# A change to a kernel

A Trainium2 kernel in Tile for eight cores. Each change is traced through the code before it is run; then its result is given, and at the end why.

## The inputs

From the reference program:

~~~python
kernel_name = 'mk_xattn_ffn_d2_seqx_r2_bf557c'
~~~

The reference program's inputs, by name, type and shape, before any split over the cores:

~~~text
x: bfloat16 [2, 2048, 512]
ctx_1024: bfloat16 [2, 128, 512]
mask_1xSxS2_ff0: bfloat16 [1, 2048, 128]
L0_xattn_kernel_q: bfloat16 [1, 1, 512, 512]
L0_xattn_kernel_k: bfloat16 [1, 1, 512, 512]
L0_xattn_kernel_v: bfloat16 [1, 1, 512, 512]
L0_xattn_bias_q: bfloat16 [512]
L0_xattn_bias_k: bfloat16 [512]
L0_xattn_bias_v: bfloat16 [512]
L0_ffn_weight: bfloat16 [512, 512]
L0_ffn_bias: bfloat16 [512]
L1_xattn_W: bfloat16 [512, 1024]
L1_xattn_b: bfloat16 [512]
L1_ffn_Wg: bfloat16 [512, 16]
L1_ffn_bg: bfloat16 [16]
L1_ffn_w1: bfloat16 [16, 512, 512]
L1_ffn_b1: bfloat16 [16, 1]
L1_ffn_w2: bfloat16 [16, 512, 512]
L1_ffn_b2: bfloat16 [16, 1]
L1_ffn_w3: bfloat16 [16, 512, 512]
L1_ffn_b3: bfloat16 [16, 1]
~~~

## The kernel

This version passes the check below. Parts that the changes do not touch are left out, as marked.

~~~python
import contextlib
# ... lines 2 to 7 stand in the diff
F16 = mybir.dt.float16
I32 = mybir.dt.int32
U16 = mybir.dt.uint16
U32 = mybir.dt.uint32
A = mybir.AluOpType
ACT = mybir.ActivationFunctionType
X = mybir.AxisListType.X
G8 = [list(range(8))]
D = 512
# ... lines 17 to 24 stand in the diff
    spec = {
        "x": ("core_a", q, None),
        "ctx_1024": ("core_a", None, None),
        "mask_1xSxS2_ff0": (None, q, None),
    }
    spec["L0_ffn_weight"] = (e8, None)
    for n in ("w1", "w2", "w3"):
        spec["L1_ffn_" + n] = (e8, None, None)
    for n in ("b1", "b2", "b3"):
        spec["L1_ffn_" + n] = (e8, None)
    return spec
def _consts():
    p = np.arange(128)
    r, a, g = p // 16, (p // 8) % 2, p % 8
    b, r4 = r // 4, r % 4
    row = b * 2 + a
    parts = {}
    parts["O"] = (row[:, None] == row[None, :]) * 1.0
    parts["maskg"] = (g[:, None] == np.arange(8)[None, :]) * 1.0
# ... lines 44 to 69 stand in the diff
    off, o = {}, 0
    cols = []
    for k, v in parts.items():
        v = np.asarray(v, np.float32)
        off[k] = (o, v.shape[1])
        o += v.shape[1]
        cols.append(v)
    return np.ascontiguousarray(np.concatenate(cols, 1)), off
def _pconsts():
    t = np.zeros((8, 128, 34), np.float32)
    for c in range(8):
        for a in range(2):
            t[c, :, a * 16 + 2 * c + a] = 1.0
        t[c, :, 32] = -512.0 * c
    return t
def kernel(tc, ins, outs):
    nc = tc.nc
    v, s, g, pe, sy = nc.vector, nc.scalar, nc.gpsimd, nc.tensor, nc.sync
    out = outs[0]
    cn, coff = _consts()
    ctab = nc.inline_tensor(cn, name="ctab")
    itab = nc.inline_tensor(np.eye(128, dtype=np.float32), name="itab")
    ptab = nc.inline_tensor(_pconsts(), name="ptab")
    pid = sy.partition_id()
    with (
        tc.sbuf_pool(name="w", bufs=1) as W,
        tc.sbuf_pool(name="t2", bufs=2) as T2,
        tc.sbuf_pool(name="t4", bufs=4) as T4,
        tc.sbuf_pool(name="j2", bufs=2) as J2,
        tc.psum_pool(name="mm", bufs=4) as PM,
        tc.psum_pool(name="tr", bufs=2) as PT,
        tc.psum_pool(name="sm", bufs=2) as PS,
        tc.tile_pool(name="dr", bufs=1, space=bass.MemoryType.DRAM) as DP,
    ):
        estk = contextlib.ExitStack()
        EP = estk.enter_context(tc.sbuf_pool(name="early", bufs=1))
        def mm():
            return PM.tile([128, 512], F32, name="mmt", tag="mm")
        def trp(dt):
            return PT.tile([128, 512], dt, name="trt", tag="tr")
        def sm(n):
            return PS.tile([128, n], F32, name="smt", tag="sm")
        ident0 = W.tile([128, 128], F32, name="ident0")
        sy.dma_start(out=ident0[:], in_=itab[:])
        xt = []
        for t in range(NT):
            xx = EP.tile([128, D], BF, name=f"xt{t}")
            sy.dma_start(out=xx[:], in_=ins["x"][0, t * 128:(t + 1) * 128, :])
            xt.append(xx)
        def ldw(name, ap, eng, P=None):
            t = (P or EP).tile([128, 4, 512], BF, name=name)
            eng.dma_start(out=t[:], in_=ap)
            return t
        wq = ldw("wq", ins["L0_xattn_kernel_q"][0, 0].rearrange("(c p) e -> p c e", p=128), s)
        wfs = EP.tile([128, 256], BF, name="wfs")
        for h in range(2):
            sy.dma_start(out=wfs[h * 64:(h + 1) * 64, :], in_=ins["L0_ffn_weight"][:, h * 256:(h + 1) * 256])
        ctx = EP.tile([128, D], BF, name="ctx")
        sy.dma_start(out=ctx[:], in_=ins["ctx_1024"][0])
        bqk = W.tile([128, 2, 4], BF, name="bqk")
        sy.dma_start(out=bqk[:, 0], in_=ins["L0_xattn_bias_q"][:].rearrange("(c p) -> p c", p=128))
        sy.dma_start(out=bqk[:, 1], in_=ins["L0_xattn_bias_k"][:].rearrange("(c p) -> p c", p=128))
        rows = W.tile([1, 3, 512], BF, name="rows")
        sy.dma_start(out=rows[:, 0], in_=ins["L0_xattn_bias_v"][:].unsqueeze(0))
        wk = ldw("wk", ins["L0_xattn_kernel_k"][0, 0].rearrange("(c p) e -> p c e", p=128), s)
        msk = EP.tile([128, NT, 128], BF, name="msk")
        sy.dma_start(out=msk[:], in_=ins["mask_1xSxS2_ff0"][0].rearrange("(t p) k -> p t k", p=128))
        wv = ldw("wv", ins["L0_xattn_kernel_v"][0, 0].rearrange("(c p) e -> p c e", p=128), s)
        sy.dma_start(out=rows[:, 1], in_=ins["L0_ffn_bias"][:].unsqueeze(0))
        sy.dma_start(out=rows[:, 2], in_=ins["L1_xattn_b"][:].unsqueeze(0))
        wx1 = ldw("wx1", ins["L1_xattn_W"][:, 0:512].rearrange("(c p) d -> p c d", p=128), sy)
        wx2 = ldw("wx2", ins["L1_xattn_W"][:, 512:1024].rearrange("(c p) d -> p c d", p=128), sy)
        wg = W.tile([128, 4, 16], BF, name="wg")
        sy.dma_start(out=wg[:], in_=ins["L1_ffn_Wg"][:].rearrange("(c p) e -> p c e", p=128))
        bgt = W.tile([128, 1], BF, name="bgt")
        sy.dma_start(out=bgt[:], in_=ins["L1_ffn_bg"][:].unsqueeze(1).unsqueeze(1).broadcast_to([16, 8, 1]))
        C = W.tile([128, cn.shape[1]], F32, name="C")
        sy.dma_start(out=C[:], in_=ctab[:])
        PC = W.tile([128, 34], F32, name="PC")
        sy.dma_start(out=PC[:], in_=ptab[bass.ds(pid, 1)].rearrange("o p f -> p (o f)"))
        eb = W.tile([128, 6], BF, name="eb")
        for i, n in enumerate(("b1", "b2", "b3")):
            sy.dma_start(out=eb[:, 2 * i:2 * i + 2], in_=ins["L1_ffn_" + n][:].rearrange("e o -> o e").broadcast_to([128, 2]))
        ew = []
        for a in range(2):
            ew.append([ldw(f"e{a}{n}", ins["L1_ffn_" + n][a].rearrange("(c p) o -> p c o", p=128), sy, W)
                       for n in ("w1", "w2", "w3")])
        def c(name):
            o, n = coff[name]
            return C[:, o:o + n]
        identf = ident0[:]
        identb = W.tile([128, 128], BF, name="identb")
# ... lines 162 to 164 left out
        onesb = W.tile([1, 128], BF, name="onesb")
# ... lines 166 to 172 left out
        KS = float(1.0 / np.sqrt(512.0))
        n1 = []
        for t in range(NT):
# ... lines 176 to 181 left out
            s.activation(sd[:], mv[:, 1:2], ACT.Sqrt, bias=epst[:])
            v.reciprocal(rstd[:], sd[:])
            nt = EP.tile([128, D], F32R, name=f"n1_{t}", tag=f"A{t}")
            v.tensor_scalar(nt[:], xt[t][:], mv[:, 0:1], rstd[:], A.subtract, A.mult)
            n1.append(nt)
        n1T = []
        for cb in range(4):
            ps = trp(F32R)
            for t in range(NT):
                pe.transpose(ps[:, t * 128:(t + 1) * 128], n1[t][:, cb * 128:(cb + 1) * 128], identr[:])
            nt = EP.tile([128, 512], F32R, name=f"n1T{cb}", tag=f"B{cb}")
            s.copy(nt[:], ps[:])
            n1T.append(nt)
        wqr = []
        for cb in range(4):
            wt = EP.tile([128, 512], F32R, name=f"wqr{cb}", tag=f"D{cb}")
            if cb % 2:
                s.copy(wt[:], wq[:, cb])
            else:
                v.tensor_copy(wt[:], wq[:, cb])
            wqr.append(wt)
# ... lines 203 to 206 left out
        v.tensor_reduce(bm[:], d3, X, A.max, apply_absolute_value=True)
        xs = EP.tile([128, NB], F32, name="xsw")
        v.tensor_scalar(xs[:], bm[:], 1.0 / 7.5, 1e-30, A.mult, A.max)
        inv = EP.tile([128, NB], F32, name="invw")
        v.reciprocal(inv[:], xs[:])
        yw = EP.tile([128, NB, 32], F32, name="yw")
        v.tensor_tensor(yw[:], d3, inv[:].unsqueeze(2).broadcast_to([128, NB, 32]), A.mult)
        cw = EP.tile([128, NB, 32], F32, name="cw")
        s.activation(cw[:], yw[:], ACT.Abs)
        v.tensor_scalar(cw[:], cw[:], 1.0, MAGIC, A.max, A.mult)
        v.tensor_tensor(yw[:], cw[:], yw[:], A.subtract)
        v.tensor_tensor(yw[:], cw[:], yw[:], A.subtract)
        wd = EP.tile([128, 256], F32R, name="wd")
        v.tensor_tensor(wd[:].rearrange("p (b k) -> p b k", k=32), yw[:], xs[:].unsqueeze(2).broadcast_to([128, NB, 32]), A.mult)
# ... lines 221 to 224 left out
        s.copy(wdm[:], pw[:])
        wdA = EP.tile([128, 8, 256], F32R, name="wdA")
        with tc.collective(replica_groups=G8, shared_outs=[wdA[:]], sems=1, stream="a") as cc:
            inc = cc.remote_dma_broadcast_einops(wdA[:], wdm[:], remote_sem=cc.sems[0], repeat="R p f -> S p R f")
            cc.wait_inc(cc.sems[0], inc, acquire=[wdA[:]])
# ... lines 230 to 235 left out
        v.tensor_scalar(bqf[:, 1], bqk[:, 1], KS, None, A.mult)
        ctxT = EP.tile([128, 4, 128], BF, name="ctxT")
        ps = PT.tile([128, 512], BF, name="trb", tag="tr")
        for cb in range(4):
            pe.transpose(ps[:, cb * 128:(cb + 1) * 128], ctx[:, cb * 128:(cb + 1) * 128], identb[:])
        v.tensor_copy(ctxT[:].rearrange("p c k -> p (c k)"), ps[:])
        qT = []
        for e in range(4):
            pq = mm()
            for cb in range(4):
                pe.matmul(pq[:], wqr[cb][:, e * 128:(e + 1) * 128], n1T[cb][:], start=cb == 0, stop=cb == 3)
            qt = EP.tile([128, 512], F32R, name=f"qT{e}", tag=f"C{e}")
            s.activation(qt[:], pq[:], ACT.Relu, bias=bqf[:, 0, e:e + 1])
            qT.append(qt)
        kT = EP.tile([128, 4, 128], F32R, name="kT")
        for eb_ in range(4):
            pk = sm(128)
            for cb in range(4):
                pe.matmul(pk[:], wk[:, cb, eb_ * 128:(eb_ + 1) * 128], ctxT[:, cb], start=cb == 0, stop=cb == 3)
            s.activation(kT[:, eb_], pk[:], ACT.Relu, bias=bqf[:, 1, eb_:eb_ + 1], scale=KS)
        psc = mm()
# ... lines 257 to 259 left out
        ps = PT.tile([128, 512], BF, name="trb", tag="tr")
        for t in range(NT):
            pe.transpose(ps[:, t * 128:(t + 1) * 128], msk[:, t], identb[:])
        v.tensor_copy(mT[:], ps[:])
        sT = EP.tile([128, 512], F32R, name="sT")
        v.scalar_tensor_tensor(sT[:], psc[:], 0.0, mT[:], A.max, A.add)
        vr = EP.tile([128, 512], F32R, name="vr")
        pv = mm()
        for cb in range(4):
            pe.matmul(pv[:], ctxT[:, cb], wv[:, cb], start=cb == 0, stop=False)
        pe.matmul(pv[:], onesb[:], rows[:, 0], start=False, stop=True)
        s.activation(vr[:], pv[:], ACT.Relu)
        xr = W.tile([128, NT, 512], F32, name="xr")
        rowt = W.tile([128, NT, ROW], U16, name="rowt")
        lg = W.tile([128, 512], F32, name="lg")
        vT = W.tile([128, 8, NT, 2], F32, name="vT")
        x1, dd, n3, n4 = {}, {}, {}, {}
        rs1, nme, ssq = {}, {}, {}
        def lnstats(key, t, src, acc):
            nm = T4.tile([128, 1], F32, name="nmean" + key)
            v.tensor_scalar(nm[:], acc[:], -1.0 / 512.0, None, A.mult)
            nme[key, t] = nm
        def lnvar(key, t, src, junk):
            sq = T4.tile([128, 1], F32, name="ssq" + key)
            s.activation(junk, src, ACT.Square, bias=nme[key, t][:], accum_out=sq[:])
            va = T4.tile([128, 1], F32, name="var" + key)
            s.activation(va[:], sq[:], ACT.Sqrt, bias=epst[:], scale=1.0 / 512.0)
            rs = T4.tile([128, 1], F32, name="rs" + key)
            v.reciprocal(rs[:], va[:])
            rs1[key, t] = rs
        for t in range(NT):
            pa = mm()
            pe.matmul(pa[:], sT[:, t * 128:(t + 1) * 128], vr[:], start=True, stop=True)
            x1[t] = EP.tile([128, 512], F32, name=f"x1_{t}")
            acc = T4.tile([128, 1], F32, name="acc1")
            v.scalar_tensor_tensor(x1[t][:], pa[:], 0.0, xt[t][:], A.max, A.add, accum_out=acc[:])
            lnstats("1", t, x1[t][:], acc)
        for t in range(NT):
            dd[t] = EP.tile([128, 512], F32, name=f"d_{t}")
            v.tensor_scalar(dd[t][:], x1[t][:], nme["1", t][:], None, A.add)
            jk = J2.tile([128, 512], BF, name="junkb")
            lnvar("1", t, x1[t][:], jk[:])
        bms, xss, ys_, ccs, xds = {}, {}, {}, {}, {}
        for t in range(NT):
            bm = T4.tile([128, 16], F32, name="bm")
            d3 = dd[t][:].rearrange("p (b k) -> p b k", k=32)
            v.tensor_reduce(bm[:], d3, X, A.max, apply_absolute_value=True)
            xs = T4.tile([128, 16], F32, name="xs")
            v.tensor_scalar(xs[:], bm[:], rs1["1", t][:], 1.0 / 7.5, A.mult, A.mult)
            v.tensor_scalar(xs[:], xs[:], 1e-30, None, A.max)
            inv = T4.tile([128, 16], F32, name="inv")
            v.reciprocal(inv[:], xs[:])
            v.tensor_scalar(inv[:], inv[:], rs1["1", t][:], None, A.mult)
            y = EP.tile([128, 16, 32], F32, name=f"y_{t}", tag=f"E{t}")
            v.tensor_tensor(y[:], d3, inv[:].unsqueeze(2).broadcast_to([128, 16, 32]), A.mult)
            cc_ = EP.tile([128, 16, 32], F32, name=f"cc_{t}", tag=f"F{t}")
            s.activation(cc_[:], y[:], ACT.Abs)
            xss[t], ys_[t], ccs[t] = xs, y, cc_
        for t in range(NT):
            y, cc_ = ys_[t], ccs[t]
            v.tensor_scalar(cc_[:], cc_[:], 1.0, MAGIC, A.max, A.mult)
            g.tensor_tensor(y[:], cc_[:], y[:], A.subtract)
            v.tensor_tensor(y[:], cc_[:], y[:], A.subtract)
            xd = EP.tile([128, 512], F32R, name=f"xd_{t}", tag=f"A{t}")
            g.tensor_tensor(xd[:].rearrange("p (b k) -> p b k", k=32), y[:],
                            xss[t][:].unsqueeze(2).broadcast_to([128, 16, 32]), A.mult)
            xds[t] = xd
        w1T, w2T = [], []
        for src, dst, tg in ((wx1, w1T, "H"), (wx2, w2T, "G")):
            for cb in range(4):
                ps = PT.tile([128, 512], BF, name="trb", tag="tr")
                for o in range(4):
                    pe.transpose(ps[:, o * 128:(o + 1) * 128], src[:, o, cb * 128:(cb + 1) * 128], identb[:])
                wt = EP.tile([128, 512], F32R, name=f"wxT{len(dst)}{tg}", tag=f"{tg}{cb}")
                s.copy(wt[:], ps[:])
                dst.append(wt)
        cm = W.tile([128, 4], F32, name="cm")
        v.tensor_reduce(cm[:], ctxT[:], X, A.add)
        cmb = EP.tile([128, 4, 2], F32R, name="cmb")
        v.tensor_scalar(cmb[:], cm[:].unsqueeze(2).broadcast_to([128, 4, 2]), 1.0 / 128.0, None, A.mult)
        pb = PS.tile([2, 512], F32, name="pbx", tag="sm")
        for cb in range(4):
            pe.matmul(pb[:], cmb[:, cb], w2T[cb][:], start=cb == 0, stop=False)
        pe.matmul(pb[:], onesb[:, 0:2], rows[:, 2], start=False, stop=True)
        bxh = W.tile([2, 512], F32R, name="bxh")
# ... lines 345 to 350 stand in the diff
        v.tensor_copy(bgf[:], bgt[:])
        ebf = W.tile([128, 6], F32, name="ebf")
        v.tensor_copy(ebf[:], eb[:])
        neg2 = W.tile([2, 128], F32R, name="neg2")
        v.tensor_scalar(neg2[:], onesf[:], -1.0, None, A.mult)
        x2 = {}
        for t in range(NT):
            ps = trp(F32R)
            for cb in range(4):
                pe.transpose(ps[:, cb * 128:(cb + 1) * 128], xds[t][:, cb * 128:(cb + 1) * 128], identr[:])
            xdT = EP.tile([128, 4, 128], F32R, name=f"xdT_{t}", tag=f"B{t}")
            s.copy(xdT[:].rearrange("p c k -> p (c k)"), ps[:])
            pf = mm()
            pe.matmul(pf[:], onesb[:], rows[:, 1], start=True, stop=False)
            for cb in range(4):
                pe.matmul(pf[:], xdT[:, cb], wdT(cb), start=False, stop=cb == 3)
            x2[t] = EP.tile([128, 512], F32, name=f"x2_{t}", tag=f"d_{t}")
            acc = T4.tile([128, 1], F32, name="acc2")
            v.scalar_tensor_tensor(x2[t][:], pf[:], 0.0, x1[t][:], A.add, A.add, accum_out=acc[:])
            lnstats("2", t, x2[t][:], acc)
            jk = J2.tile([128, 512], BF, name="junkb")
            lnvar("2", t, x2[t][:], jk[:])
        for t in range(NT):
            n3[t] = EP.tile([128, 512], F32R, name=f"n3_{t}", tag=f"C{t}")
            v.tensor_scalar(n3[t][:], x2[t][:], nme["2", t][:], rs1["2", t][:], A.add, A.mult)
            ps = trp(F32R)
            for cb in range(4):
                pe.transpose(ps[:, cb * 128:(cb + 1) * 128], n3[t][:, cb * 128:(cb + 1) * 128], identr[:])
            n3T = EP.tile([128, 4, 128], F32R, name=f"n3T_{t}", tag=f"D{t}")
            s.copy(n3T[:].rearrange("p c k -> p (c k)"), ps[:])
            px = mm()
            pe.matmul(px[:], neg2[:], bx2[:], start=True, stop=False)
            for cb in range(4):
                pe.matmul(px[:], n3T[:, cb], w1T[cb][:], start=False, stop=cb == 3)
            acc = T4.tile([128, 1], F32, name="acc3")
            v.scalar_tensor_tensor(xr[:, t], px[:], 0.0, x2[t][:], A.add, A.add, accum_out=acc[:])
            lnstats("3", t, xr[:, t], acc)
            jk = J2.tile([128, 512], BF, name="junkb")
            lnvar("3", t, xr[:, t], jk[:])
        for t in range(NT):
            n4[t] = EP.tile([128, 512], F32, name=f"n4_{t}", tag=f"E{t}")
            v.tensor_scalar(n4[t][:], xr[:, t], nme["3", t][:], rs1["3", t][:], A.add, A.mult)
            ps = trp(F32)
            for cb in range(4):
                pe.transpose(ps[:, cb * 128:(cb + 1) * 128], n4[t][:, cb * 128:(cb + 1) * 128], identf)
            n4T = EP.tile([128, 4, 128], F32, name=f"n4T_{t}", tag=f"F{t}")
            s.copy(n4T[:].rearrange("p c k -> p (c k)"), ps[:])
            pl = sm(128)
            for cb in range(4):
                pe.matmul(pl[:], wgr[:, cb].rearrange("p e g -> p (e g)"), n4T[:, cb], start=cb == 0, stop=cb == 3)
            s.activation(lg[:, t * 128:(t + 1) * 128], pl[:], ACT.Identity, bias=bgf[:])
            pl2 = sm(128)
            pe.transpose(pl2[:], lg[:, t * 128:(t + 1) * 128], identf)
            lsrc = pl2[:].rearrange("p (e g) -> p e g", g=8)[:, :, 0]
            v.tensor_copy(rowt[:, t, 512:544].bitcast(F32), lsrc)
            v.tensor_copy(vT[:, :, t, :], lsrc.rearrange("p (s a) -> p s a", a=2))
            g.tensor_copy(rowt[:, t, 0:512].bitcast(BF), n4[t][:])
        estk.close()
        lstk = contextlib.ExitStack()
        L = lstk.enter_context(tc.sbuf_pool(name="late", bufs=1, reuse_waits="tile"))
# ... lines 411 to 431 stand in the diff
        pst = sm(8)
        pe.matmul(pst[:], c("O"), strep[:].rearrange("p a b -> p (a b)"), start=True, stop=True)
# ... lines 434 to 617 stand in the diff
~~~

## The check

Each version is built for the chip and then run in the instruction-level simulator with its race detector on. The run must end, and the outputs must be finite and agree with the reference within bounds. A version can fail by a data race, a semaphore race, a deadlock, NaN or inf, wrong values, a read of memory that it has not written, or a refusal by the build. The simulator fills memory that was never written with NaN and refuses most reads of bytes that still belong to an earlier tile. Tile gives a tile its slot at its first write; tiles of one tag take their slots in the order in which the code first writes them, while other ready work may be reordered; a deadlock over slots is found when the kernel is built. The race detector takes semaphore waits and drains, with what follows from them, as order. Queue order serves between TensorE's matmuls and transposes, except in the row-tile case below; on another engine it does not order a compute instruction's write after an earlier compute instruction's read, whatever the distance. It also counts as data races, when nothing orders them, two engines on one PSUM bank and 32-partition quadrant, reads included; two matmuls from different row tiles of one tiling mode into one bank and quadrant; and two Pool instructions in which different Q7 cores both read or both write the same 16 partitions, the cores being counted from each operand's start partition. A wait on an engine's compute instruction covers its earlier compute instructions. Most reads of SBUF or PSUM bytes last written under another tensor's name are refused, padding included.

## Change 1, to the kernel above

~~~diff
--- before.py
+++ after.py
@@ -2,6 +2,7 @@
 import numpy as np
 import concourse.bass as bass
 from concourse import mybir
+from concourse.libnrt import PhysicalAddress, get_dma_mask_from_physical, logical_to_physical_core_id
 F32 = mybir.dt.float32
 F32R = mybir.dt.float32r
 BF = mybir.dt.bfloat16
@@ -17,8 +18,7 @@
 NT = 4
 RS = 2048.0
 ROW = D + 32
-NITER = 7
-NG = 8
+NITER = 5
 def input_shard_spec():
     q = ("core_b", "hbm")
     e8 = ("core_a", "core_b", "hbm")
@@ -44,26 +44,22 @@
     parts["maskr"] = ((r4[:, None] == np.arange(4)[None, :]) & (g == 0)[:, None]) * 1.0
     parts["rowsel"] = ((row[:, None] == np.arange(4)[None, :]) & ((g == 0) & (r4 == 0))[:, None]) * 1.0
     parts["rowsum"] = ((row[:, None] == np.arange(4)[None, :]) & (g == 0)[:, None]) * 1.0
-    parts["g1"] = (g[:, None] + 1.0)
-    parts["wk"] = np.tile((9.0 ** -(np.arange(NITER) + 1))[None, :], (128, 1))
-    parts["gk"] = (g[:, None] + 1.0) * (9.0 ** -(np.arange(NITER) + 1))[None, :]
+    ks = 17.0 ** -(np.arange(NITER) + 1)
+    stp = np.zeros((128, 4, NITER))
+    stp[:, 0] = ks
+    stp[:, 1] = (2 * g[:, None] + 1) * ks
+    stp[:, 2] = -(2 * g[:, None] + 2) * ks
+    stp[:, 3] = -ks
+    parts["steps"] = stp.reshape(128, 4 * NITER)
+    parts["need"] = np.tile(np.repeat([127.5, -1793.0], 8)[None, :], (128, 1))
     parts["ones"] = np.ones((128, 128))
     parts["U"] = (p[:, None] < p[None, :]) * 1.0
     parts["iota16"] = np.tile(np.arange(16)[None, :], (128, 1))
     parts["iota8"] = np.tile(np.arange(8)[None, :], (128, 1))
-    parts["pidx"] = p[:, None] * 1.0
-    parts["tilei"] = np.tile(np.repeat(np.arange(16), 8)[None, :], (128, 1))
-    j = np.arange(128)
-    E = np.zeros((128, 2, 128))
-    for a_ in range(2):
-        for h in range(16):
-            E[a_ * 16 + h, a_] = (j // 8) == h
-    parts["E"] = E.reshape(128, 256)
-    wm = np.zeros((128, 2, 8))
-    for l in range(8):
-        wm[:, 0, l] = (p % 8 == l) * 128.0
-        wm[:, 1, l] = (p % 8 == l) * 1.0
-    parts["wmask"] = wm.reshape(128, 16)
+    parts["tok"] = np.arange(16)[None, :] * 128.0 + p[:, None]
+    parts["blk"] = ((p[:, None] // 16) == np.repeat(np.arange(4), 8)[None, :]) * 1.0
+    parts["E"] = ((p[:, None] % 16) == (np.arange(128) // 8)[None, :]) * 1.0
+    parts["wmask"] = ((p[:, None] % 8) == np.arange(8)[None, :]) * 1.0
     parts["base4"] = np.tile(np.array([0, 0, RS, RS])[None, :], (128, 1))
     parts["reset"] = np.tile((np.arange(64) % 16 != 0)[None, :] * 1.0, (128, 1))
     parts["iota512"] = np.tile(np.arange(512)[None, :], (128, 1))
@@ -345,6 +341,16 @@
         s.copy(bxh[:], pb[:])
         bx2 = W.tile([2, 512], F32R, name="bx2")
         v.scalar_tensor_tensor(bx2[:], bxh[:], identf[0:2, 1:2], pb[:], A.mult, A.subtract)
+        Oh = W.tile([128, 128], F16, name="Oh")
+        g.tensor_copy(Oh[:], c("O"))
+        Uh = W.tile([128, 128], F16, name="Uh")
+        g.tensor_copy(Uh[:], c("U"))
+        Eh = W.tile([64, 128], F16, name="Eh")
+        g.tensor_copy(Eh[:], c("E")[0:64, :])
+        tokh = W.tile([128, 16], F16, name="tokh")
+        g.tensor_copy(tokh[:], c("tok"))
+        io16 = W.tile([128, 512], F16, name="io16")
+        g.tensor_copy(io16[:], c("iota512"))
         wgr = W.tile([128, 4, 16, 8], F32, name="wgr")
         v.tensor_copy(wgr[:], wg[:].unsqueeze(3).broadcast_to([128, 4, 16, 8]))
         bgf = W.tile([128, 1], F32, name="bgf")
@@ -411,21 +417,20 @@
         lgA = W.tile([128, 512], F32, name="lgA")
         vA = W.tile([128, 8, NT * 2], F32, name="vA")
         tab = DP.tile([4096, ROW], U16, name="tab")
-        with tc.collective(replica_groups=G8, shared_outs=[lgA[:], vA[:]], sems=2, stream="a") as cc:
+        with tc.collective(replica_groups=G8, shared_outs=[lgA[:], vA[:], tab[:]], sems=3, stream="a") as cc:
             inc = cc.remote_dma_broadcast_einops(lgA[:], lg[:], remote_sem=cc.sems[0], rearrange="R (S q) f -> S (R q) f")
             inc2 = cc.remote_dma_broadcast_einops(vA[:], vT[:].rearrange("p s t a -> p s (t a)"), remote_sem=cc.sems[1],
                                                   rearrange="R p S f -> S p R f")
+            inc3 = cc.remote_dma_broadcast_einops(tab[:].rearrange("(r t p) f -> p r t f", r=8, p=128), rowt[:],
+                                                  remote_sem=cc.sems[2], repeat="R p t f -> S p R t f")
             cc.wait_inc(cc.sems[0], inc, acquire=[lgA[:]])
             cc.wait_inc(cc.sems[1], inc2, acquire=[vA[:]])
-        with tc.collective(replica_groups=G8, shared_outs=[tab[:]], sems=1, stream="b") as cc:
-            inc = cc.remote_dma_broadcast_einops(tab[:].rearrange("(r t p) f -> p r t f", r=8, p=128), rowt[:],
-                                                 remote_sem=cc.sems[0], repeat="R p t f -> S p R t f")
-            cc.wait_inc(cc.sems[0], inc, acquire=[tab[:]])
-        Oh = W.tile([128, 128], F16, name="Oh")
-        v.tensor_copy(Oh[:], c("O"))
+            cc.wait_inc(cc.sems[2], inc3, acquire=[tab[:]])
+        cmx = W.tile([128, 32], F32, name="cmx")
+        v.tensor_reduce(cmx[:], lgA[:].rearrange("p (k u) -> p k u", u=16), X, A.max)
         st = W.tile([128, 2], F32, name="st")
-        v.tensor_reduce(st[:, 0:1], lgA[:], X, A.max)
-        v.tensor_reduce(st[:, 1:2], lgA[:], X, A.min)
+        v.tensor_reduce(st[:, 0:1], cmx[:], X, A.max)
+        v.tensor_reduce(st[:, 1:2], cmx[:], X, A.min)
         strep = W.tile([128, 2, 4], F32, name="strep")
         for i in range(2):
             v.tensor_scalar(strep[:, i], c("maskr"), st[:, i:i + 1], None, A.mult)
@@ -434,184 +439,212 @@
         gm = W.tile([128, 2], F32, name="gm")
         v.tensor_reduce(gm[:, 0:1], pst[:, 0:4], X, A.max)
         v.tensor_reduce(gm[:, 1:2], pst[:, 4:8], X, A.min)
-        wd0 = W.tile([128, 1], F32, name="wd0")
-        v.tensor_tensor(wd0[:], gm[:, 0:1], gm[:, 1:2], A.subtract)
-        wks = W.tile([128, NITER], F32, name="wks")
-        v.tensor_scalar(wks[:], c("wk"), wd0[:], None, A.mult)
-        gks = W.tile([128, NITER], F32, name="gks")
-        v.tensor_scalar(gks[:], c("gk"), wd0[:], None, A.mult)
-        lo = gm[:, 1:2]
-        for k in range(NITER):
-            thr = T2.tile([128, 1], F32, name="thr")
-            v.tensor_tensor(thr[:], lo, gks[:, k:k + 1], A.add)
-            junk = T2.tile([128, 512], BF, name="junk")
-            cnt = T2.tile([128, 1], F32, name="cnt")
-            v.tensor_scalar(junk[:], lgA[:], thr[:], None, A.is_ge, A.add, accum_out=cnt[:])
-            ch = T2.tile([128, 8], F16, name="ch")
-            v.tensor_scalar(ch[:], c("maskg"), cnt[:], None, A.mult)
-            pc = sm(8)
-            pe.matmul(pc[:], Oh[:], ch[:], start=True, stop=True)
-            gej = T2.tile([128, 8], F32, name="gej")
-            m = T2.tile([128, 1], F32, name="mcnt")
-            v.tensor_scalar(gej[:], pc[:], 127.5, None, A.is_ge, A.add, accum_out=m[:])
-            lo2 = T2.tile([128, 1], F32, name="lo2")
-            v.scalar_tensor_tensor(lo2[:], m[:], wks[:, k:k + 1], lo, A.mult, A.add)
-            lo = lo2[:]
+        wid = W.tile([128, 1], F32, name="wid")
+        v.tensor_tensor(wid[:], gm[:, 0:1], gm[:, 1:2], A.subtract)
+        sc = W.tile([128, 4, NITER], F32, name="sc")
+        v.tensor_scalar(sc[:].rearrange("p a k -> p (a k)"), c("steps"), wid[:], None, A.mult)
         ngm = W.tile([128, 1], F32, name="ngm")
         v.tensor_scalar(ngm[:], gm[:, 0:1], -1.0, None, A.mult)
-        ej = L.tile([128, 512], F32, name="ej")
+        lo = gm[:, 1:2]
+        thr = W.tile([128, 2], F32, name="thr0")
+        v.scalar_tensor_tensor(thr[:, 0:1], lo, 1.0, sc[:, 1, 0:1], A.mult, A.add)
+        v.scalar_tensor_tensor(thr[:, 1:2], lo, -1.0, sc[:, 2, 0:1], A.mult, A.add)
         sume = W.tile([128, 1], F32, name="sume")
-        s.activation(ej[:], lgA[:], ACT.Exp, bias=ngm[:], accum_out=sume[:])
-        bc = W.tile([128, 3, 4], F32, name="bc")
-        v.tensor_scalar(bc[:, 0], c("rowsel"), lo, None, A.mult)
-        v.tensor_scalar(bc[:, 1], c("rowsel"), ngm[:], None, A.mult)
-        v.tensor_scalar(bc[:, 2], c("rowsum"), sume[:], None, A.mult)
-        pbc = sm(12)
-        pe.matmul(pbc[:], c("ones"), bc[:].rearrange("p a b -> p (a b)"), start=True, stop=True)
-        thr4 = W.tile([128, 12], F32, name="thr4")
-        v.tensor_copy(thr4[:], pbc[:])
-        rsum = W.tile([128, 4], F32, name="rsum")
-        v.reciprocal(rsum[:], thr4[:, 8:12])
-        m4 = W.tile([128, 2, 2, 16], F32, name="m4")
-        vview = vA[:].rearrange("p (b r) (t a) -> p b a (r t)", b=2, a=2) if False else None
+        for k in range(NITER):
+            last = k == NITER - 1
+            junk = T2.tile([128, 512], BF, name="junk")
+            cnt = T2.tile([128, 2], F32, name="cnt")
+            v.tensor_scalar(junk[:], lgA[:], thr[:, 0:1], None, A.is_ge, A.add, accum_out=cnt[:, 0:1])
+            junk2 = T2.tile([128, 512], BF, name="junk2")
+            cnta = T2.tile([128, 1], F32, name="cnta")
+            s.activation(junk2[:], lgA[:], ACT.Sign, bias=thr[:, 1:2], accum_out=cnta[:])
+            ch = T2.tile([128, 8], F16, name="ch")
+            cha = T2.tile([128, 8], F16, name="cha")
+            v.tensor_scalar(ch[:], c("maskg"), cnt[:, 0:1], None, A.mult)
+            s.activation(cha[:], c("maskg"), ACT.Identity, scale=cnta[:])
+            pc = sm(16)
+            pe.matmul(pc[:, 0:8], Oh[:], ch[:], start=True, stop=True)
+            pe.matmul(pc[:, 8:16], Oh[:], cha[:], start=True, stop=True)
+            base = T2.tile([128, 2], F32, name="base")
+            if not last:
+                v.scalar_tensor_tensor(base[:, 0:1], lo, 1.0, sc[:, 1, k + 1:k + 2], A.mult, A.add)
+                v.scalar_tensor_tensor(base[:, 1:2], lo, -1.0, sc[:, 2, k + 1:k + 2], A.mult, A.add)
+            gej = T2.tile([128, 16], F32, name="gej")
+            m = T2.tile([128, 1], F32, name="mcnt")
+            v.scalar_tensor_tensor(gej[:], pc[:], 1.0, c("need"), A.mult, A.is_ge, accum_out=m[:])
+            if not last:
+                thr = T2.tile([128, 2], F32, name="thr")
+                v.scalar_tensor_tensor(thr[:, 0:1], m[:], sc[:, 0, k:k + 1], base[:, 0:1], A.mult, A.add)
+                v.scalar_tensor_tensor(thr[:, 1:2], m[:], sc[:, 3, k:k + 1], base[:, 1:2], A.mult, A.add)
+            lo2 = T2.tile([128, 1], F32, name="lo2")
+            v.scalar_tensor_tensor(lo2[:], m[:], sc[:, 0, k:k + 1], lo, A.mult, A.add)
+            lo = lo2[:]
+        ones = c("ones")
+        bc = W.tile([128, 4], F32, name="bc")
+        v.tensor_scalar(bc[:], c("rowsel"), lo, None, A.mult)
+        pbc = sm(4)
+        pe.matmul(pbc[:], ones, bc[:], start=True, stop=True)
+        m4 = W.tile([128, 4, 16], F32, name="m4")
         for b in range(2):
-            for a in range(2):
-                src = vA[:, 4 * b:4 * b + 4, :].rearrange("p r (t a) -> p (r t) a", a=2)[:, :, a]
-                v.tensor_scalar(m4[:, b, a], src, thr4[:, 2 * b + a:2 * b + a + 1], None, A.is_ge)
-        m4f = m4[:].rearrange("p b a t -> p (b a t)")
-        cs = W.tile([128, 4, 16], F32, name="cs")
+            v.tensor_tensor(m4[:, 2 * b:2 * b + 2, :], vA[:, 4 * b:4 * b + 4, :].rearrange("p r (t a) -> p a (r t)", a=2),
+                            pbc[:, 2 * b:2 * b + 2].unsqueeze(2).broadcast_to([128, 2, 16]), A.is_ge)
+        m4f = m4[:].rearrange("p r t -> p (r t)")
+        cs = W.tile([128, 4, 16], F16, name="cs")
         csf = cs[:].rearrange("p r t -> p (r t)")
         v.tensor_tensor_scan(csf, c("reset"), m4f, 0.0, A.mult, A.add)
-        tot = W.tile([128, 4], BF, name="tot")
-        v.tensor_copy(tot[:], cs[:, :, 15])
-        Ub = W.tile([128, 128], BF, name="Ub")
-        v.tensor_copy(Ub[:], c("U"))
         pp = sm(4)
-        pe.matmul(pp[:], Ub[:], tot[:], start=True, stop=True)
-        v.scalar_tensor_tensor(csf, m4f, -1001.0, csf, A.mult, A.add)
-        posi = W.tile([128, 64], I32, name="posi")
-        posf = W.tile([128, 4, 16], F32, name="posf")
-        v.tensor_scalar(csf, csf, 1000.0, None, A.add)
-        v.tensor_tensor(posf[:], cs[:], pp[:].unsqueeze(2).broadcast_to([128, 4, 16]), A.add)
-        v.tensor_copy(posi[:], posf[:].rearrange("p r t -> p (r t)"))
-        jl = W.tile([128, 64], I32, name="jl")
-        jh = W.tile([128, 64], I32, name="jh")
+        pe.matmul(pp[:], Uh[:], cs[:, :, 15], start=True, stop=True)
+        qf = W.tile([128, 4, 16], F32, name="qf")
+        v.scalar_tensor_tensor(qf[:].rearrange("p r t -> p (r t)"), m4f, -1001.0, csf, A.mult, A.add)
+        posi = W.tile([128, 4, 16], I32, name="posi")
+        v.scalar_tensor_tensor(posi[:], qf[:], 1000.0, pp[:].unsqueeze(2).broadcast_to([128, 4, 16]), A.add, A.add)
+        jl = W.tile([128, 4, 16], I32, name="jl")
+        jh = W.tile([128, 4, 16], I32, name="jh")
         v.tensor_scalar(jl[:], posi[:], 7, None, A.bitwise_and)
         v.tensor_scalar(jh[:], posi[:], 3, None, A.logical_shift_right)
-        ohA = L.tile([128, 2, 16, 2, 16], BF, name="ohA")
-        ohB = L.tile([128, 2, 16, 2, 2, 8], BF, name="ohB")
-        jh4 = jh[:].rearrange("p (b a t) -> p b a t", b=2, a=2)
-        jl4 = jl[:].rearrange("p (b a t) -> p b a t", b=2, a=2)
-        for b in range(2):
-            for a in range(2):
-                v.tensor_tensor(ohA[:, b, :, a], jh4[:, b, a].unsqueeze(2).broadcast_to([128, 16, 16]),
-                                c("iota16").unsqueeze(1).broadcast_to([128, 16, 16]), A.is_equal)
-                v.tensor_tensor(ohB[:, b, :, a, 1], jl4[:, b, a].unsqueeze(2).broadcast_to([128, 16, 8]),
-                                c("iota8").unsqueeze(1).broadcast_to([128, 16, 8]), A.is_equal)
-                v.tensor_tensor(ohB[:, b, :, a, 0], ohB[:, b, :, a, 1],
-                                c("tilei").rearrange("p (t l) -> p t l", l=8), A.mult)
-                v.tensor_scalar(ohB[:, b, :, a, 1], ohB[:, b, :, a, 1], c("pidx"), None, A.mult)
-        Zs = W.tile([32, 2, 32], BF, name="Zs")
-        Eb = W.tile([32, 256], BF, name="Eb")
-        v.tensor_copy(Eb[:], c("E")[0:32, :])
-        px4 = sm(64)
-        for b in range(2):
-            pz = PS.tile([32, 32], F32, name="pz", tag="sm")
-            for t in range(16):
-                pe.matmul(pz[:], ohA[:, b, t].rearrange("p a j -> p (a j)"),
-                          ohB[:, b, t].rearrange("p a c l -> p (a c l)"), start=t == 0, stop=t == 15)
-            v.tensor_copy(Zs[:, b], pz[:])
-        for b in range(2):
-            for a in range(2):
-                rr = 2 * b + a
-                pe.matmul(px4[:, rr * 16:(rr + 1) * 16], Eb[:, a * 128:(a + 1) * 128], Zs[:, b, a * 16:(a + 1) * 16],
-                          start=True, stop=True)
-        ix = W.tile([128, 4, 16], F32, name="ix")
-        v.tensor_tensor(ix[:], px4[:].rearrange("p (r x) -> p r x", x=16),
-                        c("wmask").unsqueeze(1).broadcast_to([128, 4, 16]), A.mult)
+        ohA = L.tile([128, 4, 16, 16], F16, name="ohA")
+        ohB = L.tile([128, 4, 16, 8], F16, name="ohB")
+        v.tensor_tensor(ohB[:], jl[:].unsqueeze(3).broadcast_to([128, 4, 16, 8]),
+                        c("iota8").unsqueeze(1).unsqueeze(1).broadcast_to([128, 4, 16, 8]), A.is_equal)
+        g.tensor_tensor(ohB[:], ohB[:], tokh[:].unsqueeze(1).unsqueeze(3).broadcast_to([128, 4, 16, 8]), A.mult)
+        v.tensor_tensor(ohA[:], jh[:].unsqueeze(3).broadcast_to([128, 4, 16, 16]),
+                        c("iota16").unsqueeze(1).unsqueeze(1).broadcast_to([128, 4, 16, 16]), A.is_equal)
+        pz = PS.tile([64, 32], F32, name="pz", tag="sm")
+        for t in range(16):
+            pe.matmul(pz[:], ohA[:, :, t, :], ohB[:, :, t, :], start=t == 0, stop=t == 15)
+        Zs = W.tile([64, 32], F16, name="Zs")
+        v.tensor_tensor(Zs[:], pz[:], c("blk")[0:64, :], A.mult)
+        px4 = sm(32)
+        pe.matmul(px4[:], Eh[:], Zs[:], start=True, stop=True)
+        ix = W.tile([128, 4, 8], F32, name="ix")
+        v.tensor_tensor(ix[:], px4[:].rearrange("p (r x) -> p r x", x=8),
+                        c("wmask").unsqueeze(1).broadcast_to([128, 4, 8]), A.mult)
         ixf = W.tile([128, 4], F32, name="ixf")
         v.tensor_reduce(ixf[:], ix[:], X, A.add)
-        v.tensor_tensor(ixf[:], ixf[:], c("base4"), A.add)
         ixu = W.tile([128, 4], U32, name="ixu")
-        v.tensor_copy(ixu[:], ixf[:])
+        v.tensor_tensor(ixu[:], ixf[:], c("base4"), A.add)
+        xg = {}
+        for rr in (0, 2, 1, 3):
+            xgt = L.tile([128, ROW], U16, name=f"xg{rr}")
+            g.indirect_dma_start(out=xgt[:], out_offset=None, in_=tab[:],
+                                 in_offset=bass.IndirectOffsetOnAxis(ap=ixu[:, rr:rr + 1], axis=0))
+            xg[rr] = xgt
         isend = W.tile([128, 8, 2], F32, name="isend")
-        for b in range(2):
-            v.tensor_copy(isend[:, 4 * b:4 * b + 4], ixf[:, 2 * b:2 * b + 2].unsqueeze(1).broadcast_to([128, 4, 2]))
+        v.tensor_tensor(isend[:].rearrange("p (b q) a -> p b q a", b=2),
+                        ixf[:].rearrange("p (b a) -> p b a", b=2).unsqueeze(2).broadcast_to([128, 2, 4, 2]),
+                        c("base4").rearrange("p (b a) -> p b a", b=2).unsqueeze(2).broadcast_to([128, 2, 4, 2]), A.add)
         iA = W.tile([128, 8, 2], F32, name="iA")
         with tc.collective(replica_groups=G8, shared_outs=[iA[:]], sems=1, stream="a") as cc:
             inc = cc.remote_dma_broadcast_einops(iA[:], isend[:], remote_sem=cc.sems[0], rearrange="R p S f -> S p R f")
             cc.wait_inc(cc.sems[0], inc, acquire=[iA[:]])
-        xg = []
-        for rr in range(4):
-            xgt = L.tile([128, ROW], U16, name=f"xg{rr}")
-            g.indirect_dma_start(out=xgt[:], out_offset=None, in_=tab[:],
-                                 in_offset=bass.IndirectOffsetOnAxis(ap=ixu[:, rr:rr + 1], axis=0))
-            xg.append(xgt)
+        pwm = mm()
+        for i in range(10):
+            pe.matmul(pwm[0:32, :], Zs[:], io16[0:64, :], start=True, stop=True)
+        ej = L.tile([128, 512], F32, name="ej")
+        s.activation(ej[:], lgA[:], ACT.Exp, bias=ngm[:], accum_out=sume[:])
+        bc2 = W.tile([128, 2, 4], F32, name="bc2")
+        v.tensor_scalar(bc2[:, 0], c("rowsel"), ngm[:], None, A.mult)
+        v.tensor_scalar(bc2[:, 1], c("rowsum"), sume[:], None, A.mult)
+        pb2 = sm(8)
+        pe.matmul(pb2[:], ones, bc2[:].rearrange("p a b -> p (a b)"), start=True, stop=True)
+        thr4 = W.tile([128, 8], F32, name="thr4")
+        v.tensor_copy(thr4[:], pb2[:])
+        rsum = W.tile([128, 4], F32, name="rsum")
+        v.reciprocal(rsum[:], thr4[:, 4:8])
         val = W.tile([128, 4], F32, name="val")
-        for b in range(2):
-            for a in range(2):
-                rr = 2 * b + a
-                sj = T2.tile([128, 16], F32, name="sj")
-                lv = T2.tile([128, 1], F32, name="lv")
-                v.tensor_tensor(sj[:], xg[rr][:, 512:544].bitcast(F32), PC[:, a * 16:(a + 1) * 16], A.mult)
-                v.tensor_reduce(lv[:], sj[:], X, A.add)
-                ev = T2.tile([128, 1], F32, name="ev")
-                s.activation(ev[:], lv[:], ACT.Exp, bias=thr4[:, 4 + rr:5 + rr])
-                v.tensor_tensor(val[:, rr:rr + 1], ev[:], rsum[:, rr:rr + 1], A.mult)
+        vb = W.tile([128, 4], F32, name="vb")
+        xgT, h1, h2 = {}, {}, {}
+        ST = L.tile([128, 2, 8, 512], BF, name="ST")
         rel = W.tile([128, 8, 2], F32, name="rel")
-        v.tensor_scalar(rel[:], iA[:], PC[:, 32:33], None, A.add)
-        io16 = W.tile([128, 512], F16, name="io16")
-        v.tensor_copy(io16[:], c("iota512"))
-        ST = L.tile([128, 2, 8, 512], BF, name="ST")
+        def layer(a, li, cur, name):
+            h = L.tile([128, 4, 256], BF, name=name)
+            for o in range(4):
+                ph = mm()
+                for cb in range(4):
+                    pe.matmul(ph[:, 0:256], ew[a][li][:, cb, o * 128:(o + 1) * 128], cur[:, cb], start=cb == 0, stop=cb == 3)
+                if o % 2:
+                    v.tensor_scalar(h[:, o], ph[:, 0:256], ebf[:, 2 * li + a:2 * li + a + 1], 0.0, A.add, A.max)
+                else:
+                    s.activation(h[:, o], ph[:, 0:256], ACT.Relu, bias=ebf[:, 2 * li + a:2 * li + a + 1])
+            return h
         for a in range(2):
-            for r in range(8):
-                v.tensor_scalar(ST[:, a, r], io16[:], rel[:, r, a:a + 1], None, A.is_equal)
-        yA = []
-        for a in range(2):
-            xgT = L.tile([128, 4, 2, 128], BF, name=f"xgT{a}", tag="xgT")
+            xt_ = L.tile([128, 4, 2, 128], BF, name=f"xgT{a}")
             for b in range(2):
                 ps = PT.tile([128, 512], BF, name="trb", tag="tr")
                 for cb in range(4):
                     pe.transpose(ps[:, cb * 128:(cb + 1) * 128], xg[2 * b + a][:, cb * 128:(cb + 1) * 128].bitcast(BF), identb[:])
-                v.tensor_copy(xgT[:, :, b, :], ps[:].rearrange("p (c k) -> p c k", c=4))
-            cur = xgT[:].rearrange("p c b k -> p c (b k)")
-            for li in range(2):
-                h = L.tile([128, 4, 256], BF, name=f"h{a}{li}", tag=f"h{li}")
-                for o in range(4):
-                    ph = mm()
-                    for cb in range(4):
-                        pe.matmul(ph[:, 0:256], ew[a][li][:, cb, o * 128:(o + 1) * 128], cur[:, cb], start=cb == 0, stop=cb == 3)
-                    if o % 2:
-                        v.tensor_scalar(h[:, o], ph[:, 0:256], ebf[:, 2 * li + a:2 * li + a + 1], 0.0, A.add, A.max)
-                    else:
-                        s.activation(h[:, o], ph[:, 0:256], ACT.Relu, bias=ebf[:, 2 * li + a:2 * li + a + 1])
-                cur = h[:]
+                if b:
+                    s.copy(xt_[:, :, b, :], ps[:].rearrange("p (c k) -> p c k", c=4))
+                else:
+                    v.tensor_copy(xt_[:, :, b, :], ps[:].rearrange("p (c k) -> p c k", c=4))
+            xgT[a] = xt_
+            h1[a] = layer(a, 0, xt_[:].rearrange("p c b k -> p c (b k)"), f"h1{a}")
+        v.tensor_scalar(rel[:], iA[:], PC[:, 32:33], None, A.add)
+        def onehots(a):
+            for r in range(8):
+                v.tensor_scalar(ST[:, a, r], io16[:], rel[:, r, a:a + 1], None, A.is_equal)
+        for rr in (0, 2, 1, 3):
+            a = rr % 2
+            sj = T2.tile([128, 16], F32, name="sj")
+            lv = T2.tile([128, 1], F32, name="lv")
+            v.tensor_tensor(sj[:], xg[rr][:, 512:544].bitcast(F32), PC[:, a * 16:(a + 1) * 16], A.mult)
+            v.tensor_reduce(lv[:], sj[:], X, A.add)
+            ev = T2.tile([128, 1], F32, name="ev")
+            s.activation(ev[:], lv[:], ACT.Exp, bias=thr4[:, rr:rr + 1])
+            v.tensor_tensor(val[:, rr:rr + 1], ev[:], rsum[:, rr:rr + 1], A.mult)
+            v.tensor_tensor(vb[:, rr:rr + 1], val[:, rr:rr + 1], ebf[:, 4 + a:5 + a], A.mult)
+        yA, ysd = [], []
+        h2[0] = layer(0, 1, h1[0], "h20")
+        onehots(0)
+        h2[1] = layer(1, 1, h1[1], "h21")
+        for a in range(2):
             ys = L.tile([128, 8, 512], BF, name=f"ys{a}")
             for b in range(2):
                 rr = 2 * b + a
                 py = mm()
                 for cb in range(4):
-                    pe.matmul(py[:], cur[:, cb, b * 128:(b + 1) * 128], ew[a][2][:, cb], start=cb == 0, stop=cb == 3)
-                v.tensor_scalar(ys[:, 4 * b], py[:], ebf[:, 4 + a:5 + a], val[:, rr:rr + 1], A.add, A.mult)
+                    pe.matmul(py[:], h2[a][:, cb, b * 128:(b + 1) * 128], ew[a][2][:, cb], start=cb == 0, stop=cb == 3)
+                if b:
+                    s.activation(ys[:, 4 * b], py[:], ACT.Identity, bias=vb[:, rr:rr + 1], scale=val[:, rr:rr + 1])
+                else:
+                    v.tensor_scalar(ys[:, 4 * b], py[:], ebf[:, 4 + a:5 + a], val[:, rr:rr + 1], A.add, A.mult)
                 for q in range(1, 4):
                     v.tensor_copy(ys[:, 4 * b + q], ys[:, 4 * b])
             yt = L.tile([128, 8, 512], BF, name=f"yA{a}")
-            with tc.collective(replica_groups=G8, shared_outs=[yt[:]], sems=1, stream="a") as cc:
+            with tc.collective(replica_groups=G8, shared_outs=[yt[:]], sems=1, stream="ab"[a]) as cc:
                 inc = cc.remote_dma_broadcast_einops(yt[:], ys[:], remote_sem=cc.sems[0], rearrange="R p S f -> S p R f")
                 cc.wait_inc(cc.sems[0], inc, acquire=[yt[:]])
             yA.append(yt)
-        fin = L.tile([128, NT, 512], BF, name="fin")
-        for t in range(NT):
-            po = mm()
-            for a in range(2):
-                for r in range(8):
-                    pe.matmul(po[:], ST[:, a, r, t * 128:(t + 1) * 128], yA[a][:, r], start=a == 0 and r == 0, stop=a == 1 and r == 7)
-            v.tensor_tensor(fin[:, t], po[:], xr[:, t], A.add)
-        every = L.tile([128, 8, NT, 512], BF, name="every")
-        with tc.collective(replica_groups=G8, shared_outs=[every[:]], sems=1, stream="a") as cc:
-            inc = cc.remote_dma_broadcast_einops(every[:], fin[:], remote_sem=cc.sems[0], repeat="R p t f -> S p R t f")
-            cc.wait_inc(cc.sems[0], inc, acquire=[every[:]])
+        onehots(1)
+        po, fin, every = [], [], []
+        for t in range(NT):
+            p_ = mm()
+            for r in range(8):
+                pe.matmul(p_[:], ST[:, 0, r, t * 128:(t + 1) * 128], yA[0][:, r], start=r == 0, stop=False)
+            po.append(p_)
+        for t in range(NT):
+            for r in range(8):
+                pe.matmul(po[t][:], ST[:, 1, r, t * 128:(t + 1) * 128], yA[1][:, r], start=False, stop=r == 7)
+            f = L.tile([128, 512], BF, name=f"fin{t}")
+            v.tensor_tensor(f[:], po[t][:], xr[:, t], A.add)
+            fin.append(f)
+            every.append(L.tile([128, 8, 512], BF, name=f"every{t}"))
+        with tc.collective(replica_groups=G8, shared_outs=[e[:] for e in every], sems=NT, stream="f") as cc:
+            for arm in tc.SwitchCoreId([mybir.EngineType.Pool], n=128):
+                r = arm.logical % 8
+                def phys(k):
+                    return PhysicalAddress.from_phys(logical_to_physical_core_id(arm.logical - r + k, arm.node_id_4),
+                                                     node_id=arm.node_id_4)
+                dst = phys(0)
+                mask = get_dma_mask_from_physical(arm.pa.phys, dst.phys)
+                tot = sum(bin(get_dma_mask_from_physical(phys(k).phys, dst.phys)).count("1") for k in range(8))
+                for t in range(NT):
+                    cc.remote_dma(every[t][:, r], fin[t][:], remote_sem=cc.sems[t], pid=dst.pnc,
+                                  routing_id=dst.rid, dma_engine_mask=mask)
+                    if r == 0:
+                        cc.wait_inc(cc.sems[t], tot, acquire=[every[t][:]])
         o4 = out[:].rearrange("b s d -> (b s) d").rearrange("(r t p) d -> p r t d", r=8, p=128)
-        for r in range(8):
-            (sy if r % 2 else s).dma_start(out=o4[:, r], in_=every[:, r])
+        with tc.If(pid == 0):
+            for t in range(NT):
+                sy.dma_start(out=o4[:, :, t], in_=every[t][:])
         lstk.close()
~~~

### Trace

1. Hunks in order.
 - Import of `PhysicalAddress` and two helpers.
 - `NITER` 7→5, `NG` dropped.
 - Constants: `g1, wk, gk, pidx, tilei` go; `steps, need, tok, blk` arrive; `E` and `wmask` change shape.
 - F16 copies `Oh, Uh, Eh, tokh, io16`, made early on Pool in pool `W`.
 - `tab` joins the `lgA`/`vA` collective as `sems[2]`; `cmx` added.
 - Search rewritten: `thr0`, tags `thr, base, cnta, cha, junk2`, PSUM `pc` `[128,16]`.
 - Selection: `m4, cs, posi, ohA, ohB, pz, px4, ixu`; gathers come before the `iA` collective.
 - Ten matmuls into `pwm`; softmax sums moved later.
 - Expert layers: `xgT{a}`, `h1{a}`, `h2{a}`, `vb`.
 - `yA` streams "a"/"b"; four `po` banks; `fin{t}`, `every{t}`.
 - Final remote DMAs to one core; output under `tc.If(pid == 0)`.

2. Constants. Removed names `g1, wk, gk, pidx, tilei` have no printed reader after the change. `ks` has 5 entries; `stp[:, 1] = (2 * g[:, None] + 1) * ks` broadcasts [128,1] by [5]. `steps` has 20 columns, matching `sc` [128,4,5]. The table `C` shrinks.

3. Lower bound. Is min(`cmx`) a valid start? Each partition gives 512/16 = 32 chunk maxima, and a row holds 4 source cores at a given g, so 128 chunks. Each chunk has a value at or above the minimum of the maxima, so at least 128 values pass. The invariant "count ≥ 128 at lo" holds.

4. Search, k=0. `thr[:,0]` = lo+(2g+1)·wid/17; `thr[:,1]` = −lo−(2g+2)·wid/17, the Sign bias. Together the multiples are 1 to 16. The Sign total is n_ge − n_lt = 2n−2048; n=128 gives −1792, n=127 gives −1794, and `need` is −1793, so the cut is right. Per-partition counts are within ±512, exact in F16. `m` counts passing thresholds, and `lo2` = lo + m·`sc[:,0,k]`. At k=2, `base` uses `k+1`=3 and `thr` adds `m` times step 2; the sign in column 1 comes from `-ks`. At k=4 (`last`) neither `base` nor `thr` is written; the unwritten `base` tile takes no slot, since a slot comes at the first write. Resolution is wid/17^5, about wid/1.4 million, coarser than 9^7 but with a tighter starting interval.

5. PSUM `pc`. Two `start=True` matmuls share a bank. Does the second destroy the first? The Trainium skill's PSUM page says the first-matmul flag clears written-bits, not data; neither group accumulates further, so columns 0:8 survive. `v.scalar_tensor_tensor(gej[:], pc[:], 1.0, c("need"), ...)` has one PSUM input. Its `accum_out` with `is_ge` as the second operation must sum; earlier uses paired it with `A.add`. The Trainium skill does not say how that accumulator combines; some risk stays.

6. Selection. `vA` viewed as "p a (r t)" has r stride 8 and t stride 2 over 4, so it merges to 16 elements. `m4[:, 2b:2b+2]` is [128,2,16] against `pbc` broadcast from PSUM: one PSUM input. `cs` restarts every 16 columns and reaches at most 16, exact in F16; whether the builder objects to an F16 scan output cannot be read here. `posi` for a selected token is cs−1001+1000+pp = rank; for others it is at least 1000, so `jh` ≥ 125 and matches none of 0..15.

7. Index matrix. `tok` = t·128+p, at most 2047, exact in F16. `ohA[:, :, t, :]` gives 4×16 = 64 stationary columns and `ohB[:, :, t, :]` gives 4×8 = 32 moving columns, so `pz` [64,32] fits. Off-diagonal row blocks hold finite junk, and `blk` zeroes them. `Eh` keeps jh = j//8; `wmask` keeps j%8. The sum is the token of rank j. `base4` adds 2048 for batch 1, and `tab` has 4096 rows, so the gathers stay in bounds.

8. Pool operands. `g.tensor_tensor(ohB...)` is SBUF only, in place element by element, starting at partition 0, as are the copies including `Eh` on 0:64. No Q7 core takes another's partitions. Three free dimensions in `tokh` and `isend` fit three step/count pairs.

9. Slots in tag `sm` (2). Order: last `pc`, `pbc`, `pp`, `pz`, `px4`, `pb2`. `pz` needs `pbc` freed, which is read by `m4` before `pp`. `px4` needs `pp` freed, read by `posi` before `ohA`. `pb2` waits for `pz`, freed by `Zs`. No cycle.

10. Tag `mm` (4). `pwm` is written ten times by TensorE and never read; its inputs `Zs` and `io16` are written and finite. Then come the `ph` and `py` tiles, then four `p_` held open. Do they block anything that `yA[1]` needs? All `py` tiles are first written before them, and no `mm` tile follows. Each `po[t]` fills a bank of its own with one `start`, so the second pass, `start=False`, accumulates on live bits.

11. Layers. `h1`/`h2` have distinct names, so none waits on a tag. The `b=1` path computes py·val + `vb` with `vb` = val·bias, equal to (py+bias)·val. `thr4` is now eight wide: 0:4 minus max, 4:8 sum; `bias=thr4[:, rr:rr + 1]` and `thr4[:, 4:8]` agree. `onehots(0)` and `onehots(1)` fill `ST[:, a]` before the matmuls that read them. Late pool growth is about 2 KiB for `xgT` and 4 KiB for `h`, less 1 KiB for `ohB`; `every` stays 32 KiB in total.

12. `tab` move. Its own wait on `sems[2]` with `acquire=[tab[:]]` stays and precedes the gathers, which also depend on `ixu`. `iA` keeps its wait before `rel`.

13. Final gather. Each core sends `fin[t]` to slot r of `every[t]` on core 0. Core 0 waits for `tot`, the sum of engine counts over the masks all eight senders use, computed from the same helper. Can core 0 stall the others? Senders with r≠0 never wait for `tot` there; core 0's send t precedes its wait t, so no cycle. Four semaphores, one per t, keep increments apart. Each DMA's data lands before the full count, as the Trainium skill's DMA page states.

14. Output. `with tc.If(pid == 0)` lets only core 0 read `every`, and only core 0 acquired it, so no unwritten tile is read elsewhere. The other cores no longer write `out`. Whether the check reads those copies is not in the printed lines; the code plainly treats core 0's as the result. The layout `o4[:, :, t]` is [p, r, d], equal to `every[t]`.

15. Weighing. No printed line yields a certain fault. The riskiest new access is the read of `every[t]` after the hand-built remote DMAs, closed by `cc.wait_inc(cc.sems[t], tot, acquire=[every[t][:]])` on the only core that reads it. Residual risks are the unwritten outputs on seven cores, the `is_ge` accumulator and a builder check on the F16 scan. The forecast is a pass.

Verdict before the run: it passes the check (chance of passing: 69 in 100).

### Result

The version was refused by the build.

~~~text
AssertionError: matmul: the stationary operand (lhsT) lowers to [[1024, 128], [256, 4], [1, 16]], which must be a [K, M] pattern with exactly one free dimension (got 3 dims including the partition dim); slice or rearrange lhsT so its free dims merge (the compiler back end: "RHS AP can only have one free dimension")
~~~

## Trying a fix

The build refuses a stationary operand `[[1024, 128], [256, 4], [1, 16]]`. It is `ohA[:, :, t, :]` in the `pz` matmul. `ohA` is [128, 4, 16, 16], so a partition row holds 1024 elements, consecutive rows r lie 16·16 = 256 apart, and each supplies 16 adjacent elements. A run of 16 followed by a jump of 256 cannot merge into one free dimension of 64, which the stationary side requires. Change 1 set this off by putting t between r and the one-hot index. A repair has to make the 64 columns of one t adjacent. Placing t first does this without a copy and keeps the matmul's columns in r-then-j order. `ohB[:, :, t, :]` has the same split on the moving side; it gets the same layout, so both operands are flat.

~~~diff
--- before.py
+++ after.py
@@ -503,14 +503,15 @@
         v.tensor_scalar(jl[:], posi[:], 7, None, A.bitwise_and)
         v.tensor_scalar(jh[:], posi[:], 3, None, A.logical_shift_right)
-        ohA = L.tile([128, 4, 16, 16], F16, name="ohA")
-        ohB = L.tile([128, 4, 16, 8], F16, name="ohB")
-        v.tensor_tensor(ohB[:], jl[:].unsqueeze(3).broadcast_to([128, 4, 16, 8]),
-                        c("iota8").unsqueeze(1).unsqueeze(1).broadcast_to([128, 4, 16, 8]), A.is_equal)
-        g.tensor_tensor(ohB[:], ohB[:], tokh[:].unsqueeze(1).unsqueeze(3).broadcast_to([128, 4, 16, 8]), A.mult)
-        v.tensor_tensor(ohA[:], jh[:].unsqueeze(3).broadcast_to([128, 4, 16, 16]),
-                        c("iota16").unsqueeze(1).unsqueeze(1).broadcast_to([128, 4, 16, 16]), A.is_equal)
+        ohA = L.tile([128, 16, 4, 16], F16, name="ohA")
+        ohB = L.tile([128, 16, 4, 8], F16, name="ohB")
+        v.tensor_tensor(ohB[:], jl[:].rearrange("p r t -> p t r").unsqueeze(3).broadcast_to([128, 16, 4, 8]),
+                        c("iota8").unsqueeze(1).unsqueeze(1).broadcast_to([128, 16, 4, 8]), A.is_equal)
+        g.tensor_tensor(ohB[:], ohB[:], tokh[:].unsqueeze(2).unsqueeze(3).broadcast_to([128, 16, 4, 8]), A.mult)
+        v.tensor_tensor(ohA[:], jh[:].rearrange("p r t -> p t r").unsqueeze(3).broadcast_to([128, 16, 4, 16]),
+                        c("iota16").unsqueeze(1).unsqueeze(1).broadcast_to([128, 16, 4, 16]), A.is_equal)
         pz = PS.tile([64, 32], F32, name="pz", tag="sm")
         for t in range(16):
-            pe.matmul(pz[:], ohA[:, :, t, :], ohB[:, :, t, :], start=t == 0, stop=t == 15)
+            pe.matmul(pz[:], ohA[:, t].rearrange("p r j -> p (r j)"), ohB[:, t].rearrange("p r l -> p (r l)"),
+                      start=t == 0, stop=t == 15)
         Zs = W.tile([64, 32], F16, name="Zs")
         v.tensor_tensor(Zs[:], pz[:], c("blk")[0:64, :], A.mult)
~~~

With t outermost, the operands of one t are contiguous runs of 64 and 32 elements, matching `pz` [64, 32]. Row order, `blk`, `Eh` and tile sizes stay as they were, so no space is added. The transposed reads of `jl` and `jh` keep three free dimensions. The build stopped early, so a second fault may be hidden: the `is_ge` accumulator, the F16 scan output or the hand-built final DMAs. These outweigh the patch's own risk. Chance of passing: 62 in 100.

The patched version passed the check.

The run confirms that the re-laid operands build and that the patched version passes the check; it was not run on a chip. The patch cures the fault with no added wait and gives up no part of the change, since only the element order inside `ohA` and `ohB` differs. The sentence before the patch that a repair has to make the 64 columns adjacent is too strict. They need only one common step: with t innermost, `r` would step by 256 and `j` by 16 over 16 elements, which merges as well; no run tested that layout. The message names the stationary operand alone, so the new layout of `ohB` is not proven necessary.

## Why change 1 failed

The rule comes from the message: the stationary operand of this matmul must have exactly one free dimension. Two dimensions with counts above 1 merge only if the outer step equals the inner step times the inner count; the right number of columns is not enough.

Before the change `ohA` was `[128, 2, 16, 2, 16]`. In `ohA[:, b, t]` the step of `a` was 16, the length of one `j` run, so `"p a j -> p (a j)"` gave one run of 32 elements.

On a chip. The build refuses this version, so no program exists and nothing reaches a chip.

The trace in hindsight. Step 7 went wrong: "`ohA[:, :, t, :]` gives 4×16 = 64 stationary columns". It counted elements and assumed that any 64 of them can be loaded, without working out their steps from the printed shape. The removed line `ohA[:, b, t].rearrange("p a j -> p (a j)")` was a hint: the new slice dropped both its tile order and its explicit merge. Step 8 checked dimension counts for the elementwise operands `tokh` and `isend`, but no step did so for TensorE's. Step 15's "No printed line yields a certain fault" is false for the same reason: the `pz` matmul and the shape of `ohA` are printed.

Step 13 treats `cc.wait_inc` as a wait that core 0 performs. By default it executes nothing: core 0's later accesses to `every[t]` wait for the count. Its argument that send t precedes wait t was therefore not needed.

The doubts about the `is_ge` accumulator and the F16 scan output had no bearing: both stand in the patched version, which passes.

To carry over. When a change alters the layout or the slice behind a matmul's stationary operand, write out the step and count of each remaining free dimension. Without DoubleRow, those with a count above 1 must merge into one, which needs the outer step to equal the inner step times the inner count.
